# A change to a kernel

A Trainium2 kernel in raw Bass. Each change is traced through the code before it is run; then its result is given, and at the end why.

## The inputs

The reference program's inputs, by name, type and shape:

~~~text
L0_attn_hidden_states: float32 [4, 1024, 256]
L0_attn_Wq: float32 [256, 256]
L0_attn_Wk: float32 [256, 128]
L0_attn_Wv: float32 [256, 128]
L0_attn_Wo: float32 [256, 256]
L0_ffn_w1: float32 [1024, 256]
L0_ffn_b1: float32 [1024]
L0_ffn_w2: float32 [256, 1024]
L0_ffn_b2: float32 [256]
~~~

## The kernel

This version passes the check below. Parts that the changes do not touch are left out, as marked.

~~~python
from contextlib import ExitStack
import concourse.bass as bass
from concourse import mybir
F32 = mybir.dt.float32
F32R = mybir.dt.float32r
BF16 = mybir.dt.bfloat16
I32 = mybir.dt.int32
ALU = mybir.AluOpType
ACT = mybir.ActivationFunctionType
AX_X = mybir.AxisListType.X
RMAX = bass.bass_isa.ReduceOp.max
P = 128
# ... lines 13 to 19 left out
TC = CH // P
def kernel_program(nc, x, Wq, Wk, Wv, Wo, w1, b1, w2, b2, out):
    B, S, D = x.shape
    F = w1.shape[0]
    T = S // P
    NC = S // CH
    KD = D // P
    FT = F // P
    H, HD = 16, D // 16
    KVH = Wk.shape[1] // HD
    REP = H // KVH
    QT = H * HD // P
    HT = P // HD
    NQ = 4
# ... lines 34 to 39 left out
    VW = HD + 1
    assert (KD, QT, NC, T, KVH * HD) == (2, 2, 2, 8, P)
    STEPS = [(c, g, kb) for c in range(NC) for g in range(H // NQ) for kb in range(TC * (c + 1))]
    NSTEP = len(STEPS)
    NG = NC * H // NQ
    GROUP_END = [max(i for i, (c, g, _) in enumerate(STEPS) if c * (H // NQ) + g == n) for n in range(NG)]
    C1 = GROUP_END[H // NQ - 1] + 1
    NHID = 3
# ... lines 48 to 59 left out
    with ExitStack() as ctx:
# ... lines 61 to 68 left out
        before = sb("before", [P, P], BF16)
        after = sb("after", [P, P], BF16)
# ... lines 71 to 83 left out
        xn = sb("xn", [P, T, D])
# ... lines 85 to 97 left out
        def link(eng, chain, counter):
            def f(ins):
                counter[0] += 1
                ins.then_inc(chain, 1)
# ... lines 102 to 123 left out
        def set_up():
            with ExitStack() as own:
                def tile(name, shape, dt=F32):
                    return own.enter_context(nc.sbuf_tensor("s_" + name, shape, dt))
# ... lines 128 to 140 left out
                with nc.Block(no_gpsimd_drain=True) as block:
# ... lines 142 to 150 left out
                    def _(act):
# ... lines 152 to 155 left out
                        act.dma_start(xn[:, :, :], x[0].rearrange("(t p) d -> p t d", p=P)).then_inc(x_in, 16)
                        act.wait_ge(wqkv_in, 48)
                        for src, (hi, _) in w_columns():
                            act.activation(hi, src, ACT.Copy).then_inc(w_first, 1)
# ... lines 160 to 195 left out
                    def _(dve):
                        lk = link(dve, set_dve, [0])
                        for n, (nat, s) in enumerate(((w1_nat, w1_in), (w2_nat, w2_in))):
# ... lines 199 to 201 left out
                            dve.tensor_reduce(wsum[:, n, T:T + 1], wsum[:, n, 0:T], AX_X, ALU.add).then_inc(wabs_done, 1)
# ... lines 203 to 213 left out
                        def ternary(n, nat):
                            flat = nat[:, :, :].rearrange("p a n -> p (a n)")
                            lk(dve.tensor_scalar(w_tmp[:, :], flat, thr[:, n, 1:2], None, ALU.is_le))
                            ins = dve.scalar_tensor_tensor(flat, flat, thr[:, n, 0:1], w_tmp[:, :], ALU.is_ge, ALU.subtract)
                            ins.then_inc(wabs_done, 1)
# ... lines 219 to 225 left out
                        dve.tensor_reduce(bound[:, 6:8], gram[:, :].rearrange("p (m n) -> p m n", n=P), AX_X, ALU.add).then_inc(gram_sum_done, 1)
# ... lines 227 to 269 left out
        def general_path():
# ... lines 271 to 289 left out
            with ExitStack() as own:
                def tile(name, shape, dt=F32):
                    return own.enter_context(nc.sbuf_tensor("g_" + name, shape, dt))
# ... lines 293 to 298 left out
                v_sb = tile("v_sb", [P, T, KVH * VW + 32 - VW])
# ... lines 300 to 308 left out
                mean_row = tile("mean_row", [P, D])
# ... lines 310 to 322 left out
                score_row = rden_bc[:, :, :].rearrange("p a n -> p (a n)")
# ... lines 324 to 350 left out
                def row_maxima():
# ... lines 352 to 357 left out
                    with nc.Block(no_gpsimd_drain=True) as block:
                        @block.sync
                        def _(sp):
                            for i in range(NPART):
                                for g in range(H // NQ):
                                    sp.dma_start(q_stack[i * HD:(i + 1) * HD, g * NQ:(g + 1) * NQ, CH:S],
                                                 q_parts[half_rows(g), g // QT, QPART[i], CH:S]).then_inc(stack_in[1], 16)
# ... lines 365 to 385 left out
                    with nc.Fori(0, T) as t:
                        with nc.Block(no_gpsimd_drain=True) as block:
# ... lines 388 to 399 left out
                            def _(dve):
# ... lines 401 to 405 left out
                                for h in range(H):
                                    dve.wait_ge(sc_done, h + 1)
                                    ps = sc_ps[:, 2 * (h % 2):2 * (h % 2) + 2, :].rearrange("p a n -> p (a n)")
                                    dve.tensor_tensor(masked, ps, mask, ALU.add).then_inc(masked_done, 1)
# ... lines 410 to 418 left out
                            def _(act):
                                act.wait_ge(max_row_done, 1)
                                act.activation(parts[:, 0, :], aux_ps[0:H, 0, 0:P], ACT.Copy).then_inc(aux_first, 1)
# ... lines 422 to 430 left out
                DOTS_AT, RANK_AT = 6, 19
                LN_AT = 5
                def jobs_of(main, prep, prev):
# ... lines 434 to 444 left out
                    if prep:
                        s = C1 if main else 0
                        s1 = C1 if main else -7
                        at = (s, s, s + 1, s + 2) if main else (1, 2, 3, 4)
# ... lines 449 to 462 left out
                def turn(b, main, prep, prev, x_next):
# ... lines 464 to 485 left out
                    with nc.Block(no_gpsimd_drain=True) as block:
                        @block.sync
                        def _(sp):
                            def stack_q(c):
                                cs = slice(c * CH, (c + 1) * CH)
                                for i in range(NPART):
                                    for g in range(H // NQ):
                                        sp.dma_start(q_stack[i * HD:(i + 1) * HD, g * NQ:(g + 1) * NQ, cs],
                                                     q_parts[half_rows(g), g // QT, QPART[i], cs]).then_inc(stack_in[c], 16)
                            def stack_k():
                                for i in range(NPART):
                                    for g in range(H // NQ):
                                        sp.dma_start(k_stack[i * HD:(i + 1) * HD, 2 * g:2 * g + 2, :],
                                                     k_parts[g * 2 * HD:(g + 1) * 2 * HD, KPART[i], :]).then_inc(kstack_in, 16)
                            def att_group(n):
                                c, g = n // (H // NQ), n % (H // NQ)
                                sp.wait_ge(att_out, n + 1)
                                if g == 0 and (c == 1 or prev):
                                    sp.wait_ge(aux_done, 1 + [i for i, j in enumerate(jobs) if j[1] == "out_proj"][n_prev - 1 + c * TC])
                                h = g * NQ
                                for q in range(NQ):
                                    row = (h % HT + q) * HD
                                    sp.dma_start(attT[row:row + HD, h // HT, :], att_raw[32 * q:32 * q + HD, :]).then_inc(att_in, 16)
                                sp.dma_start(den[h * TC:(h + NQ) * TC, :], att_raw[HD:P:32, :]).then_inc(att_in, 16)
                            def spread_rden(n):
                                sp.wait_ge(rden_done, n + 1)
                                for m in norms[n][1]:
                                    for s in range(TC):
                                        src = rden[m * HT * TC + s:(m + 1) * HT * TC:TC, :]
                                        sp.dma_start(rden_bc[:, m, s * P:(s + 1) * P],
                                                     src.unsqueeze(1).to_broadcast([HT, HD, P])).then_inc(rden_in, 16)
                            if main:
# ... lines 518 to 524 left out
                                if prep:
                                    sp.dma_start(xn[:, :, :], x_next.rearrange("(t p) d -> p t d", p=P)).then_inc(x_in, 16)
# ... lines 527 to 537 left out
                                sp.dma_start(xn[:, 0:x_end, :], xb[:, 0:x_end, :]).then_inc(xres_in, 16)
# ... lines 539 to 546 left out
                                sp.dma_start(ob[:, 0:TC, :], xn[:, 0:TC, :]).then_inc(y_out, 16)
# ... lines 548 to 552 left out
                                if prep:
                                    sp.wait_ge(att_in, 16 * (NQ + 1) * NG)
                                else:
                                    spread_rden(own + 2)
                                    for t in range(TC, T, 2):
                                        sp.wait_ge(y_done, n_prev + t + 2)
                                        sp.dma_start(ob[:, t:t + 2, :], xn[:, t:t + 2, :]).then_inc(y_out, 16)
                                sp.wait_ge(y_out, 16 * (prev + 1 + (0 if prep else TC // 2)))
                            else:
                                sp.wait_ge(q_split, QT * NC)
                                stack_k()
                                stack_q(0)
                            if prep:
                                sp.wait_ge(hid_split_pool, (1 + main) * FT // 2)
# ... lines 567 to 569 left out
                        def _(pe):
                            def job(n, kind, *a):
# ... lines 572 to 581 left out
                                elif kind == "ffn_down":
                                    t, half = a
                                    if t >= TC:
                                        pe.wait_ge(hid_split, FT // 2)
                                        pe.wait_ge(hid_split_pool, FT // 2)
# ... lines 587 to 598 left out
                                elif kind == "transpose":
                                    k, c = a
                                    pe.wait_ge(xn_done, TC * (c + 1))
# ... lines 602 to 617 left out
                                elif kind == "mean_row":
                                    pe.wait_ge(xn_done, T)
# ... lines 620 to 679 left out
                        def _(act):
                            def job(n, kind, *a):
# ... lines 682 to 691 left out
                                elif kind == "transpose" and not main:
                                    k, c = a
                                    act.wait_ge(aux_done, n + 1)
                                    act.activation(xT_hi[:, k, c * CH:(c + 1) * CH], ps, ACT.Copy).then_inc(aux_first, 1)
                                elif kind in ("k_proj", "q_proj"):
# ... lines 697 to 701 left out
                                    act.activation(dst, ps, ACT.Copy).then_inc(aux_first, 1)
# ... lines 703 to 709 left out
                                elif kind == "score_row":
                                    act.wait_ge(aux_done, n + 1)
                                    act.activation(score_row[:, a[0] * CH:(a[0] + 1) * CH], ps, ACT.Copy).then_inc(row_done, 1)
# ... lines 713 to 750 left out
                        def _(pool):
                            def residual(t, u):
# ... lines 753 to 758 left out
                                pool.tensor_tensor(x_tile, x_tile, gate[:, t % TC, :], ALU.add).then_inc(y_done, 1)
# ... lines 760 to 769 left out
                        def _(dve):
# ... lines 771 to 779 left out
                            def job(n, kind, *a):
                                bank, before_it = bank_of[n]
                                ps = aux_ps[:, bank, :]
                                if kind == "ffn_up":
# ... lines 784 to 786 left out
                                    ins = dve.tensor_copy(h_hi[:, f, :], whole)
                                    if u % 2:
                                        ins.then_inc(hi_done, 1)
# ... lines 790 to 792 left out
                                elif kind == "ffn_down" and a[1]:
# ... lines 794 to 797 left out
                                    dve.tensor_tensor(gate[:, t % TC, :], ps[:, 0:D], b2_bc[:, :], ALU.add).then_inc(z_done, 1)
# ... lines 799 to 819 left out
                                elif kind in ("k_proj", "q_proj"):
# ... lines 821 to 825 left out
                                    ins = dve.tensor_tensor(resid[:, :], ps, part[0], ALU.subtract)
                                    ins.then_inc(aux_free[bank], 1)
                                    dve.wait_ge(aux_free[bank], before_it + 1)
                                    lk(dve.tensor_copy(part[1], resid[:, :]))
                                    ins = dve.tensor_tensor(part[2], resid[:, :], part[1], ALU.subtract)
                                    if kind == "q_proj":
                                        ins.then_inc(q_split, 1)
                                        dve.wait_ge(q_split, 1 + QT * c + a[0])
                                    else:
                                        lk(ins)
                                elif kind == "mean_row":
                                    dve.wait_ge(aux_done, n + 1)
                                    dve.tensor_scalar(mean_row[:, :], ps[:, 0:D], 1.0 / S, None, ALU.mult).then_inc(aux_free[bank], 1)
# ... lines 839 to 843 left out
                            def normalise_x(t):
                                for k in (t, t + 1):
                                    dve.tensor_scalar(xn[:, k, :], xn[:, k, :], mv[:, k, 0:1], rstd[:, k:k + 1], ALU.subtract, ALU.mult).then_inc(xn_done, 1)
                                dve.wait_ge(xn_done, t + 2)
# ... lines 848 to 856 left out
                            def token_scores():
# ... lines 858 to 867 left out
                                dve.tensor_tensor(score[:, :], score[:, :], score_t[:, :], ALU.add).then_inc(score_done, 1)
                            def rank(t):
# ... lines 870 to 872 left out
                                own, at = score[:, t:t + 1], slice(t * P, (t + 1) * P)
# ... lines 874 to 906 left out
                            for i in range(last_step + 1 if not main else NSTEP + LAG):
# ... lines 908 to 931 left out
                                if prep:
# ... lines 933 to 937 left out
                                    if S1 + RANK_AT <= i < S1 + RANK_AT + T:
                                        rank(i - S1 - RANK_AT)
                            if main:
                                for j in jobs_at(NSTEP + LAG - 0.5, 999):
                                    if j[1] == "out_proj" and j[2] == TC:
# ... lines 943 to 950 left out
                with nc.Fori(1, B - 1) as b:
                    turn(b, True, True, True, x[b + 1])
                turn(B - 1, True, False, True, None)
        (f_dve_chain, f_pool_chain, aux_done, aux_free0, aux_free1, xn_done, xsum_done, xT_first, xT_done, qk_first, q_split, k_split,
         v_init, v_done, far_done, dots_done, score_done, row_done, lm_done, sc_done, exp_done, tri_done, local_done, pv_done,
         att_out, att_in, rden_done, rden_in, attT_done, hi_done, lo_dve, lo_pool, z_done, gate_done, prod_done, y_done, xres_in, y_out,
         x_next_in, q_in0, q_in1, q_in2, k_in0, k_in1, k_in2, k_in3) = named(
            "f_dve_chain f_pool_chain aux_done aux_free0 aux_free1 xn_done xsum_done xT_first xT_done qk_first q_split k_split "
            "v_init v_done far_done dots_done score_done row_done lm_done sc_done exp_done tri_done local_done pv_done "
# ... lines 960 to 962 left out
        def fast_path():
            with ExitStack() as own:
                def tile(name, shape, dt=F32):
                    return own.enter_context(nc.sbuf_tensor("f_" + name, shape, dt))
                VP = KVH * VW + 32 - VW
                xT_hi = tile("xT_hi", [P, KD, S], F32R)
                xT_lo = tile("xT_lo", [P, KD, S], F32R)
                q_parts = tile("q_parts", [P, QT, 3, S], BF16)
                k_parts = tile("k_parts", [P, 3, S], BF16)
                q_stack = tile("q_stack", [P, QSLOTS, NQ, CH], BF16)
                k_stack = tile("k_stack", [P, KVH, S], BF16)
                v_sb = tile("v_sb", [P, 2, T, VP])
# ... lines 975 to 979 left out
                h_hi = tile("h_hi", [P, FT, CH], F32R)
                h_lo = tile("h_lo", [P, FT, CH], F32R)
                gate = tile("gate", [P, TC, D])
                x_res = tile("x_res", [P, TC, D])
                mean_row = tile("mean_row", [P, D])
                xsum = mean_row
                att_raw = tile("att_raw", [P, CH])
                attT = tile("attT", [P, QT, CH])
                den = tile("den", [P, P])
                rden_bc = tile("rden_bc", [P, QT, CH])
# ... lines 990 to 996 left out
                lm_pad = tile("lm_pad", [P, T + 2], BF16)
                score_row = rden_bc[:, :, :].rearrange("p a n -> p (a n)")
                junk = resid[:, :].bitcast(BF16)
                TOTAL = B * NSTEP
                PRE, TAIL = 24, 12
                GROUPS = H // NQ
# ... lines 1003 to 1037 stand in the diff
                    first_job[j[1:]] = n
                def jobs_at(lo, hi):
                    return [(n,) + j[1:] for n, j in enumerate(jobs) if lo <= j[0] < hi]
                bank_of, used = [], [0, 0]
                for j in jobs:
                    if j[1] == "ffn_down" and j[4]:
                        bank_of.append(bank_of[first_job[j[1:4] + (0,)]])
# ... lines 1045 to 1049 left out
                for b in range(B):
                    for c in range(NC):
                        o, chunk = b * NSTEP, b * NC + c
                        if chunk < B * NC - 1:
                            norms.append((chunk, (0, 1), GROUPS * (chunk + 1), o + RECIP_AT[c], o + SPREAD_AT[c], o + HEADS_AT[c]))
                        else:
                            e = GEND[GROUPS * chunk + 1]
                            norms.append((chunk, (0,), GROUPS * chunk + 2, e + 5, e + 6, e + 8))
                            norms.append((chunk, (1,), GROUPS * (chunk + 1), TOTAL + 3, TOTAL + 4, TOTAL + 5))
                spread_by = [16 * TC * sum(len(n[1]) for n in norms[:i + 1]) for i in range(len(norms))]
# ... lines 1060 to 1066 stand in the diff
                with nc.Block(no_gpsimd_drain=True) as block:
                    @block.sync
                    def _(sp):
                        def fill_q(n):
                            b, c, g = n // NG, n % NG // GROUPS, n % GROUPS
                            m = g // QT
                            if n >= QSLOTS:
                                sp.wait_ge(sc_done, 2 * (GEND[n - QSLOTS] + 1))
                            sp.wait_ge(q_split, QT * NC * b + QT * c + m + 1)
                            for i in range(NPART):
                                src = q_parts[half_rows(g), m, QPART[i], c * CH:(c + 1) * CH]
                                sp.dma_start(q_stack[i * HD:(i + 1) * HD, n % QSLOTS, :, :], src).then_inc(q_in[n % QSLOTS], 16)
                        def fill_k(b, g):
                            if b:
                                sp.wait_ge(sc_done, 2 * (GEND[(b - 1) * NG + GROUPS + g] + 1))
                            sp.wait_ge(k_split, NC * (b + 1))
                            for i in range(NPART):
                                src = k_parts[g * 2 * HD:(g + 1) * 2 * HD, KPART[i], :]
                                sp.dma_start(k_stack[i * HD:(i + 1) * HD, 2 * g:2 * g + 2, :], src).then_inc(k_in[g], 16)
                        def att_group(n):
                            chunk, g = n // GROUPS, n % GROUPS
                            sp.wait_ge(att_out, n + 1)
                            if g == 0 and chunk:
                                sp.wait_ge(aux_done, first_job[("out_proj", (chunk - 1) // NC, (chunk - 1) % NC * TC + TC - 1)] + 1)
                            h = g * NQ
                            for q in range(NQ):
                                row = (h % HT + q) * HD
                                sp.dma_start(attT[row:row + HD, h // HT, :], att_raw[32 * q:32 * q + HD, :]).then_inc(att_in, 16)
                            sp.dma_start(den[h * TC:(h + NQ) * TC, :], att_raw[HD:P:32, :]).then_inc(att_in, 16)
                        def spread_rden(i):
                            sp.wait_ge(rden_done, i + 1)
                            for m in norms[i][1]:
                                for q in range(TC):
                                    src = den[m * HT * TC + q:(m + 1) * HT * TC:TC, :]
                                    sp.dma_start(rden_bc[:, m, q * P:(q + 1) * P],
                                                 src.unsqueeze(1).to_broadcast([HT, HD, P])).then_inc(rden_in, 16)
                        stored = 0
                        for s in range(-PRE, TOTAL + TAIL):
                            b, i = s // NSTEP, s % NSTEP
                            if s == -14:
                                for g in range(GROUPS):
                                    fill_k(0, g)
                                    if g < QSLOTS:
                                        fill_q(g)
                            for n in range(B * NG):
# ... lines 1112 to 1119 stand in the diff
                                sp.wait_ge(xsum_done, b + 1)
                                sp.dma_start(xn[:, :, :], x[b + 1].rearrange("(t p) d -> p t d", p=P)).then_inc(x_next_in, 16)
                            for n in range(B * NG):
                                if GEND[n] + 3 == s:
                                    att_group(n)
                            for n, (_, _, _, _, at, _) in enumerate(norms):
                                if at == s:
                                    spread_rden(n)
                            for q in range(B * NC):
                                bq, c = q // NC, q % NC
                                if bq * NSTEP + XRES_AT[c] == s:
                                    sp.wait_ge(y_out, 16 * q)
                                    sp.dma_start(x_res[:, :, :], x[bq].rearrange("(t p) d -> p t d", p=P)[:, c * TC:(c + 1) * TC, :]).then_inc(xres_in, 16)
                                if q < B * NC - 1 and bq * NSTEP + STORE_AT[c] == s:
                                    sp.wait_ge(y_done, TC * (q + 1))
                                    sp.dma_start(out[bq].rearrange("(t p) d -> p t d", p=P)[:, c * TC:(c + 1) * TC, :], x_res[:, :, :]).then_inc(y_out, 16)
                        for t in range(TC):
                            sp.wait_ge(y_done, B * T - TC + t + 1)
                            sp.dma_start(out[B - 1].rearrange("(t p) d -> p t d", p=P)[:, TC + t, :], x_res[:, t, :]).then_inc(y_out, 16)
                        sp.wait_ge(y_out, 16 * (B * NC - 1 + TC))
                    @block.tensor
                    def _(pe):
                        def job(n, kind, b, *a):
                            bank, before_it = bank_of[n]
                            ps = aux_ps[:, bank, :]
                            if before_it and not (kind == "ffn_down" and a[1]):
                                pe.wait_ge(aux_free[bank], before_it)
                            if kind == "ffn_up":
# ... lines 1148 to 1154 left out
                            elif kind == "ffn_down":
                                t, half = a
                                q, chunk = t % TC, b * NC + t // TC
                                for lo in lo_done:
                                    pe.wait_ge(lo, (FT * chunk + (half + 1) * FT // 2) // 2)
                                for f in range(half * FT // 2, (half + 1) * FT // 2):
                                    for part in (h_hi, h_lo):
                                        last = pe.matmul(ps[:, 0:D], part[:, f, q * P:(q + 1) * P], w2T[:, f, :],
                                                         start=(f == 0 and part is h_hi), stop=(f == FT - 1 and part is h_lo))
                            elif kind == "out_proj":
# ... lines 1165 to 1170 left out
                            elif kind == "transpose":
                                k, c = a
                                pe.wait_ge(xn_done, T * b + TC * (c + 1))
                                for q in range(TC):
                                    last = pe.transpose(ps[:, q * P:(q + 1) * P], xn[:, c * TC + q, k * P:(k + 1) * P], ident[:, :])
                            elif kind in ("k_proj", "q_proj"):
                                m, c = a if kind == "q_proj" else (QT, a[0])
                                pe.wait_ge(xT_done, KD * NC * b + KD * (c + 1))
                                ws, xs = slice(m * P, (m + 1) * P), slice(c * CH, (c + 1) * CH)
                                mms = [(w, xp, k) for k in range(KD) for w, xp in ((wqkv_hi, xT_hi), (wqkv_hi, xT_lo), (wqkv_lo, xT_hi))]
                                for i, (w, xp, k) in enumerate(mms):
# ... lines 1182 to 1189 stand in the diff
                                                         start=(i == 0), stop=(i == len(mms) - 1))
                            elif kind == "mean_row":
                                pe.wait_ge(xsum_done, b + 1)
                                last = pe.matmul(ps[:, 0:D], ones[:, :], xsum[:, :], start=True, stop=True)
                            elif kind == "score_row":
                                pe.wait_ge(score_done, b + 1)
# ... lines 1196 to 1198 left out
                            elif kind == "dilate":
# ... lines 1200 to 1216 left out
                        def values(s):
# ... lines 1218 to 1229 left out
                            ends = [(v_sb[:, b % 2], lo, end), (v_far, end, CH)]
                            for w, first, stop in ends:
                                if first == stop:
                                    continue
                                for q in range(NQ):
                                    j = (g * NQ + q) // REP
                                    last = pe.matmul(att_ps[32 * q:32 * q + 32, n % 2, first:stop], w[:, kb, j * VW:j * VW + 32],
# ... lines 1237 to 1239 left out
                        for s in range(-PRE, TOTAL + TAIL):
                            for j in jobs_at(s - 0.5, s):
                                job(*j)
                            if 0 <= s < TOTAL:
# ... lines 1244 to 1248 left out
                            if 0 <= s < TOTAL and s % 2:
                                scores(s, 1)
                            if s % 2 and 3 <= s < TOTAL + 3:
# ... lines 1252 to 1254 left out
                    def _(act):
                        def job(n, kind, b, *a):
                            bank, before_it = bank_of[n]
                            ps = aux_ps[:, bank, :]
                            if kind == "ffn_up":
                                c, f = a
                                u = (b * NC + c) * FT + f
# ... lines 1262 to 1265 left out
                            elif kind == "transpose" and not b:
                                k, c = a
                                act.wait_ge(aux_done, n + 1)
                                act.activation(xT_hi[:, k, c * CH:(c + 1) * CH], ps, ACT.Copy).then_inc(xT_first, 1)
                            elif kind in ("k_proj", "q_proj"):
# ... lines 1271 to 1273 left out
                                if kind == "k_proj":
                                    dst = k_parts[:, 0, cs]
                                    if b and c == 0:
                                        for g in range(GROUPS):
                                            act.wait_ge(k_in[g], 16 * NPART * b)
                                else:
                                    dst = q_parts[:, a[0], 0, cs]
                                    if b:
                                        for r in range(HT // NQ):
                                            last_fill = (b - 1) * NG + c * GROUPS + a[0] * HT // NQ + r
                                            act.wait_ge(q_in[last_fill % QSLOTS], 16 * NPART * (last_fill // QSLOTS + 1))
                                act.activation(dst, ps, ACT.Copy).then_inc(qk_first, 1)
                            elif kind == "v_proj":
# ... lines 1287 to 1298 stand in the diff
                                if a[0] == 0 and b:
                                    act.wait_ge(attT_done, norm_of(NC * (b - 1), 0) + 1)
                                act.activation(score_row[:, a[0] * CH:(a[0] + 1) * CH], ps, ACT.Copy).then_inc(row_done, 1)
                                act.wait_ge(row_done, 2 * b + a[0] + 1)
                                act.sem_inc(aux_free[bank], 1)
                        def gates(chunk):
                            act.wait_ge(z_done, TC * (chunk + 1))
                            act.activation(gate[:, :, :], gate[:, :, :], ACT.Silu).then_inc(gate_done, 1)
                        def exps(s, u):
# ... lines 1308 to 1312 left out
                            act.activation(probs[:, s % NPROB, us, lo:CH], sc_ps[:, us, lo:CH], ACT.Exp,
                                           bias=shift[:, 0:1], scale=HD ** -0.5).then_inc(exp_done, 1)
                        for s in range(-PRE, TOTAL + TAIL):
# ... lines 1316 to 1319 left out
                            if 0 <= s < TOTAL:
# ... lines 1321 to 1323 left out
                            for j in jobs_at(s, s + 0.5):
                                job(*j)
                            if 0 <= s < TOTAL and s % 2:
                                exps(s, 1)
                    @block.gpsimd
                    def _(pool):
                        lk = link(pool, f_pool_chain, [0])
# ... lines 1331 to 1346 stand in the diff
                            pool.tensor_tensor(x_res[:, t % TC, :], x_res[:, t % TC, :], gate[:, t % TC, :], ALU.add).then_inc(y_done, 1)
                        def split_rest(b, c, f):
                            u = (b * NC + c) * FT + f
                            pool.wait_ge(hi_done, u // 2 + 1)
                            pool.tensor_tensor(h_lo[:, f, :], hid[:, u % NHID, :], h_hi[:, f, :].bitcast(F32),
                                               ALU.subtract).then_inc(lo_done[1], 1)
                        def causal(s):
# ... lines 1354 to 1358 left out
                                               pattern=[[0, NQ], [1, P]], channel_multiplier=-1).then_inc(tri_done, 1)
                        for s in range(-PRE, TOTAL + TAIL):
                            for when in (jobs_at(s - 0.5, s), jobs_at(s, s + 0.5)):
                                for _, kind, b, *a in when:
                                    if kind == "out_proj":
                                        residual(b, *a)
# ... lines 1365 to 1381 stand in the diff
                            for t in range(T - 1):
                                dve.tensor_scalar(near[:, t, :], before[:, :], landmark[:, t:t + 1], None, ALU.max)
                            dve.tensor_tensor(v_far[:, :, :], v_sb[:, b % 2], landmark[:, :].unsqueeze(2).to_broadcast([P, T, VP]),
                                              ALU.mult).then_inc(far_done, 1)
                            dve.wait_ge(far_done, b + 1)
                        def local(s):
# ... lines 1388 to 1393 left out
                        def job(n, kind, b, *a):
                            bank, before_it = bank_of[n]
                            ps = aux_ps[:, bank, :]
                            if kind == "ffn_up":
                                c, f = a
                                u = (b * NC + c) * FT + f
                                dve.wait_ge(aux_free[bank], before_it + 1)
                                ins = dve.tensor_copy(h_hi[:, f, :], hid[:, u % NHID, :])
                                if u % 2:
                                    ins.then_inc(hi_done, 1)
                                else:
                                    lk(ins)
                                    dve.tensor_tensor(h_lo[:, f, :], hid[:, u % NHID, :], h_hi[:, f, :].bitcast(F32),
                                                      ALU.subtract).then_inc(lo_done[0], 1)
                            elif kind == "ffn_down" and a[1]:
# ... lines 1409 to 1413 left out
                                dve.tensor_tensor(gate[:, t % TC, :], ps[:, 0:D], b2_bc[:, :], ALU.add).then_inc(z_done, 1)
                                dve.wait_ge(z_done, tile_no + 1)
                                dve.sem_inc(aux_free[bank], 1)
                            elif kind == "out_proj":
# ... lines 1418 to 1436 left out
                            elif kind in ("k_proj", "q_proj"):
                                c = a[-1]
                                order = c if kind == "k_proj" else NC + c * QT + a[0]
                                part = [(k_parts[:, r, c * CH:(c + 1) * CH] if kind == "k_proj" else
                                         q_parts[:, a[0], r, c * CH:(c + 1) * CH]) for r in range(3)]
                                dve.wait_ge(qk_first, (QT + 1) * NC * b + order + 1)
# ... lines 1443 to 1445 left out
                                split, count_to = (k_split, NC * b + c + 1) if kind == "k_proj" else (q_split, QT * NC * b + c * QT + a[0] + 1)
                                dve.tensor_tensor(part[2], resid[:, :], part[1], ALU.subtract).then_inc(split, 1)
                                dve.wait_ge(split, count_to)
                            elif kind == "mean_row":
                                dve.wait_ge(aux_done, n + 1)
                                dve.tensor_scalar(mean_row[:, :], ps[:, 0:D], 1.0 / S, None, ALU.mult).then_inc(aux_free[bank], 1)
# ... lines 1452 to 1456 left out
                        def normalise_x(t):
                            for k in (t, t + 1):
                                dve.tensor_scalar(xn[:, k, :], xn[:, k, :], mv[:, k, 0:1], rstd[:, k:k + 1], ALU.subtract, ALU.mult).then_inc(xn_done, 1)
# ... lines 1460 to 1464 left out
                        def token_scores(b):
# ... lines 1466 to 1477 left out
                            dve.tensor_tensor(score[:, :], score[:, :], score_t[:, :], ALU.add).then_inc(score_done, 1)
                        def rank(b, t):
# ... lines 1480 to 1482 left out
                            mine, at = score[:, t:t + 1], slice(t * P, (t + 1) * P)
# ... lines 1484 to 1575 left out
~~~

## The check

Each version is built for the chip and then run in the instruction-level simulator with its race detector on. The run must end, and the outputs must be finite and agree with the reference within bounds. A version can fail by a data race, a semaphore race, a deadlock, NaN or inf, wrong values, a read of memory that it has not written, or a refusal by the build. The simulator fills memory that was never written with NaN and refuses most reads of bytes that still belong to an earlier tile.

## Change 1, to the kernel above

~~~diff
--- before.py
+++ after.py
@@ -1003,35 +1003,36 @@
                 GEND = [b * NSTEP + e for b in range(B) for e in GROUP_END]
                 TRIS = [sum(has_tri(i % NSTEP) for i in range(s + 1)) for s in range(TOTAL)]
                 LOCALS = [sum(has_local(i % NSTEP) for i in range(s + 1)) for s in range(TOTAL)]
-                LN_AT, NORMAL_AT, DOTS_AT, TOKEN_AT, RANK_AT = 5, 10, 20, 24, 32
-                RECIP_AT, SPREAD_AT, HEADS_AT = (20, 52), (21, 53), (25, 56)
-                XRES_AT, STORE_AT = (14, 46), (32, 60)
+                LN_AT, NORMAL_AT, SUM_AT, DOTS_AT, TOKEN_AT, RANK_AT = 5, 10, 11, 22, 26, 28
+                RECIP_AT, SPREAD_AT, HEADS_AT = (20, 52), (21, 53), (23, 56)
+                XRES_AT, STORE_AT = (16, 32), (29, 62)
+                FILL_K_AT = (40, 41, 42, 48)
+                UP_AT = (5.5, 19.5)
                 jobs = []
                 for b in range(B):
                     o, p = b * NSTEP, (b - 1) * NSTEP
                     if b:
-                        jobs += [(p + 16, "mean_row", b)]
-                        jobs += [(p + at, "transpose", b, n % KD, n // KD) for n, at in enumerate((19, 19, 20, 21))]
-                        jobs += [(p + 22 + c, "k_proj", b, c) for c in range(NC)]
-                        jobs += [(p + at, "q_proj", b, n % QT, n // QT) for n, at in enumerate((24, 26, 29, 31))]
-                        jobs += [(p + 30, "score_row", b, i) for i in range(2)]
-                        jobs += [(p + 41, "dilate", b)]
-                        jobs += [(p + 42, "v_proj", b, i) for i in range(2)]
-                        jobs += [(p + 43.5, "ffn_up", b, 0, f) for f in range(FT)]
+                        jobs += [(p + 19, "mean_row", b)]
+                        jobs += [(p + at, "transpose", b, n % KD, n // KD) for n, at in enumerate((20, 20, 21, 21))]
+                        jobs += [(p + 27, "score_row", b, i) for i in range(2)]
+                        jobs += [(p + 36 + c, "k_proj", b, c) for c in range(NC)]
+                        jobs += [(p + 38 + m, "q_proj", b, m, 0) for m in range(QT)]
+                        jobs += [(p + 39, "dilate", b)]
+                        jobs += [(p + 40 + 2 * i, "v_proj", b, i) for i in range(T // 2)]
                     else:
                         jobs += [(-24, "mean_row", b)]
                         jobs += [(-23 + n, "transpose", b, n % KD, n // KD) for n in range(KD * NC)]
                         jobs += [(-19, "k_proj", b, c) for c in range(NC)]
-                        jobs += [(-18 + n, "q_proj", b, n % QT, n // QT) for n in range(QT * NC)]
+                        jobs += [(-18 + m, "q_proj", b, m, 0) for m in range(QT)]
                         jobs += [(-14, "score_row", b, i) for i in range(2)]
-                        jobs += [(-13, "v_proj", b, i) for i in range(2)]
-                        jobs += [(-8.5, "ffn_up", b, 0, f) for f in range(FT)]
+                        jobs += [(-13, "v_proj", b, i) for i in range(T // 2)]
                         jobs += [(0, "dilate", b)]
-                    jobs += [(o + 10 + i, "ffn_down", b, i // 2, i % 2) for i in range(2 * TC)]
-                    jobs += [(o + 17.5, "ffn_up", b, 1, f) for f in range(FT)]
-                    jobs += [(o + 27 + t, "out_proj", b, t) for t in range(TC)]
-                    jobs += [(o + 34 + i, "ffn_down", b, TC + i // 2, i % 2) for i in range(2 * TC)]
-                    jobs += [(o + (57 + t // 2), "out_proj", b, TC + t) for t in range(TC)]
+                    jobs += [(o + 1 + 2 * m, "q_proj", b, m, 1) for m in range(QT)]
+                    jobs += [(o + at, "ffn_up", b, c, f) for c, at in enumerate(UP_AT) for f in range(FT)]
+                    jobs += [(o + 12 + i, "ffn_down", b, i // 2, i % 2) for i in range(2 * TC)]
+                    jobs += [(o + 24 + t, "out_proj", b, t) for t in range(TC)]
+                    jobs += [(o + 28 + i, "ffn_down", b, TC + i // 2, i % 2) for i in range(2 * TC)]
+                    jobs += [(o + 57 + t, "out_proj", b, TC + t) for t in range(TC)]
                 jobs.sort(key=lambda j: j[0])
                 first_job = {}
                 for n, j in enumerate(jobs):
@@ -1060,7 +1061,8 @@
                 def norm_of(chunk, k):
                     return max(i for i, n in enumerate(norms) if n[0] == chunk and k >= n[1][0])
                 def gates_at(s):
-                    return [b * NC + c for b in range(B) for c, at in enumerate((17.5, 43.5)) if b * NSTEP + at == s]
+                    return [b * NC + c for b in range(B) for c, at in enumerate((UP_AT[1], NSTEP + UP_AT[0] if b + 1 < B else 39.5))
+                            if b * NSTEP + at == s]
                 def group_of(s):
                     c, g, _ = STEPS[s % NSTEP]
                     return s // NSTEP * NG + c * GROUPS + g
@@ -1112,8 +1114,9 @@
                                 if GEND[n] + 1 == s:
                                     if n + QSLOTS < B * NG:
                                         fill_q(n + QSLOTS)
-                                    if n % NG >= GROUPS and b < B and n // NG + 1 < B:
-                                        fill_k(n // NG + 1, n % GROUPS)
+                            for g, at in enumerate(FILL_K_AT):
+                                if s >= 0 and i == at % NSTEP and 0 < s // NSTEP + (at < NSTEP) < B:
+                                    fill_k(s // NSTEP + (at < NSTEP), g)
                             if 0 <= s < TOTAL and i == 0 and b + 1 < B:
                                 sp.wait_ge(aux_done, first_job[("transpose", b, KD - 1, NC - 1)] + 1)
                                 sp.wait_ge(dots_done, T * (b + 1))
@@ -1182,8 +1185,8 @@
                                     last = pe.matmul(ps, w[:, k, ws], xp[:, k, xs], start=(i == 0), stop=(i == len(mms) - 1))
                             elif kind == "v_proj":
                                 pe.wait_ge(xT_done, KD * NC * (b + 1))
-                                for q in range(TC):
-                                    t = a[0] * TC + q
+                                for q in range(2):
+                                    t = a[0] * 2 + q
                                     mms = [(xp, w, k) for k in range(KD) for xp, w in ((xT_hi, wqkv_hi), (xT_lo, wqkv_hi), (xT_hi, wqkv_lo))]
                                     for i, (xp, w, k) in enumerate(mms):
                                         last = pe.matmul(ps[:, q * P:(q + 1) * P], xp[:, k, t * P:(t + 1) * P], w[:, k, D + P:NW],
@@ -1287,12 +1290,10 @@
                                 act.wait_ge(aux_done, n + 1)
                                 if not b:
                                     act.wait_ge(v_init, 1)
-                                for q in range(TC):
-                                    t = a[0] * TC + q
-                                    last = act.activation(v_sb[:, b % 2, t, 0:KVH * VW].rearrange("p (j w) -> p j w", w=VW)[:, :, 0:HD],
-                                                          ps[:, q * P:(q + 1) * P].rearrange("p (j d) -> p j d", d=HD), ACT.Copy)
-                                last.then_inc(v_done, 1)
-                                act.wait_ge(v_done, 2 * b + a[0] + 1)
+                                t = a[0] * 2
+                                act.activation(v_sb[:, b % 2, t:t + 2, 0:KVH * VW].rearrange("p t (j w) -> p t j w", w=VW)[:, :, :, 0:HD],
+                                               ps[:, 0:2 * P].rearrange("p (t j d) -> p t j d", t=2, d=HD), ACT.Copy).then_inc(v_done, 1)
+                                act.wait_ge(v_done, T // 2 * b + a[0] + 1)
                                 act.sem_inc(aux_free[bank], 1)
                             elif kind == "score_row":
                                 act.wait_ge(aux_done, n + 1)
@@ -1331,16 +1332,15 @@
                         lk(pool.memset(v_sb[:, :, :, :], 0.0))
                         pool.memset(v_sb[:, :, :, 0:KVH * VW].rearrange("p a t (j w) -> p (a t) j w", w=VW)[:, :, :, HD:VW],
                                     1.0).then_inc(v_init, 1)
-                        def token_sum(b):
-                            if b:
+                        def token_sum(b, t):
+                            if b and t == 1:
                                 pool.wait_ge(aux_done, first_job[("mean_row", b - 1)] + 1)
-                            for t in range(1, T):
-                                pool.wait_ge(xn_done, T * b + t + 1)
-                                ins = pool.tensor_tensor(xsum[:, :], xn[:, 0, :] if t == 1 else xsum[:, :], xn[:, t, :], ALU.add)
-                                if t < T - 1:
-                                    lk(ins)
-                                else:
-                                    ins.then_inc(xsum_done, 1)
+                            pool.wait_ge(xn_done, T * b + t + 1)
+                            ins = pool.tensor_tensor(xsum[:, :], xn[:, 0, :] if t == 1 else xsum[:, :], xn[:, t, :], ALU.add)
+                            if t < T - 1:
+                                lk(ins)
+                            else:
+                                ins.then_inc(xsum_done, 1)
                         def residual(b, t):
                             pool.wait_ge(xres_in, 16 * (b * NC + t // TC + 1))
                             pool.wait_ge(prod_done, b * T + t + 1)
@@ -1365,17 +1365,18 @@
                                     if kind == "ffn_up" and a[1] % 2:
                                         split_rest(b, *a)
                             if s == -PRE:
-                                token_sum(0)
+                                for t in range(1, T):
+                                    token_sum(0, t)
                             if 0 <= s < TOTAL:
-                                if s % NSTEP == NORMAL_AT + 4 and s // NSTEP + 1 < B:
-                                    token_sum(s // NSTEP + 1)
                                 if has_tri(s % NSTEP):
                                     causal(s)
+                                if 1 <= s % NSTEP - SUM_AT + 1 < T and s // NSTEP + 1 < B:
+                                    token_sum(s // NSTEP + 1, s % NSTEP - SUM_AT + 1)
                     @block.vector
                     def _(dve):
                         lk = link(dve, f_dve_chain, [0])
                         def commit(b):
-                            dve.wait_ge(v_done, 2 * (b + 1))
+                            dve.wait_ge(v_done, T // 2 * (b + 1))
                             if b:
                                 dve.wait_ge(pv_done, b * NSTEP - 2)
                                 dve.wait_ge(local_done, LOCALS[b * NSTEP - 1])
~~~

### Trace

1. The diff, hunk by hunk.
   - Schedule constants: new `SUM_AT`, `FILL_K_AT`, `UP_AT`; moved DOTS, TOKEN, RANK, HEADS, XRES and STORE.
   - Job list: chunk 1's `q_proj` moves to `o + 1 + 2 * m`, `v_proj` becomes T // 2 jobs, `ffn_up` and `ffn_down` move, and the last `out_proj` set becomes `o + 57 + t`.
   - `gates_at`: new times from `UP_AT`.
   - SP: `fill_k` runs by `FILL_K_AT` (`k_stack`, `k_in`).
   - PE `v_proj`: two token tiles per job (`aux_ps`).
   - ACT `v_proj`: one activation per job, `v_done` counted by T // 2.
   - Pool: `token_sum(b, t)` spread over steps (`xsum`, `xsum_done`).
   - DVE `commit`: `v_done` threshold.

2. Sizes. The assert gives NC = 2, T = 8, QT = 2, KD = 2, hence TC = 4. `STEPS` has 4 groups × 4 plus 4 groups × 8, so NSTEP = 48. `GROUP_END` is 3, 7, 11, 15, 23, 31, 39, 47. NG = 8, GROUPS = 4, `PRE, TAIL = 24, 12`.

3. `v_proj`. Does the new indexing cover all tiles? `t = a[0] * 2 + q` with a[0] = 0..3 gives tiles 0..7. Each tile writes 128 fp32 columns of one bank, 256 in all, under the 512 limit. Each tile's group finishes before the next begins, so a later `start` that clears the bank's bits, as the Trainium skill's PSUM page states, harms no open sum. ACT copies `ps[:, 0:2 * P]` into `v_sb[:, b % 2, t:t + 2, ...]`, with both views ordered (t, j, d): 2 × KVH × HD = 256 elements. ACT may read PSUM and write SBUF. `v_done` gains 4 per batch. ACT waits for `T // 2 * b + a[0] + 1` and `commit` waits for 4(b + 1). These agree.

4. `token_sum`. The guard gives t = (s % 48) − 10, so steps 11..17 issue t = 1..7. Each waits `xn_done` for T·b + t + 1, and the chain links t = 1..6. The body of `link`, past its `then_inc`, is left out. `xsum_done` rises once, at t = 7, and `mean_row` at p + 19 waits for it. Can t = 1 overwrite the aliased `mean_row` while the dots of the previous batch read it? The reload of `xn` waits `dots_done` for T·(b + 1), the new x is normalised from that load, and `xn_done` follows. The normalising wait on the load is left out; the printed part shows no break.

5. `score_row` aliases `rden_bc`. The spread is at 21, its heads at 23, and the ACT copy at 27 waits `attT_done` for `norm_of(NC * (b - 1), 0) + 1`, the chunk-0 norm of the previous batch. Ranking takes 28..35 and the next spread is at 53. SP waits `rden_done` there, whose reciprocal is queued on DVE after the ranks. `dilate` at 39 follows the last rank at 35. No conflict appears in the printed lines.

6. q and k. `qk_first` expects k0, k1, q00, q01, q10, q11 within a batch. The jobs run at p + 36, 37, 38, 39, then o + 1 and o + 3, which is that order. Chunk 1's first fill, n = 4, cannot come before step 4 unless QSLOTS exceeds 4, and `fill_q` waits `q_split` in any case. QSLOTS is left out.
   `fill_k`: at s = 40, 41, 42 the batch is s // 48 + 1, with g = 0, 1, 2. At i = 0 of the next batch g = 3 is filled, waiting for the scores of step 47. Every g is filled once per batch, and at s = TOTAL the bound `< B` excludes it.

7. FFN and residual order. At step 19, half 1 of `ffn_down` for t = 3 belongs to batch b, and `mean_row` of b + 1 is inserted later, so the stable sort puts it second. At o + 12 the previous batch's `out_proj` t = 7 precedes `ffn_down` (0, 0). `gates_at` gives 19.5 after downs 12..19, and 53.5 (39.5 in the last batch) after downs 28..35, before `out_proj` at 57. The `x_res` load at 16 follows the store at 62 − 48 = 14, and the load at 32 follows the store at 29; both wait `y_out`.

8. The end of the schedule. Is every job inside the loops? PE, ACT and Pool all run `range(-PRE, TOTAL + TAIL)`, whose last s is TOTAL + 11. The Pool loop looks up `jobs_at(s - 0.5, s)` and `jobs_at(s, s + 0.5)`, and the filter is `lo <= j[0] < hi`. The last value of j[0] reached is therefore below TOTAL + 11.5.
   For b = B − 1, o = TOTAL − 48. The jobs `o + 57 + t` fall at TOTAL + 9, + 10, + 11 and + 12. The fourth, `out_proj` for t = 7, lies outside. The old `57 + t // 2` ended at TOTAL + 10. `PRE, TAIL` stands unchanged above the diff.

9. Does anything else issue that job? Pool calls `residual(b, *a)` only inside that loop, and its printed end goes straight to `@block.vector`. `residual` holds the printed `.then_inc(y_done, 1)`. It is called for 8 tiles in each earlier batch and for 7 in the last, so `y_done` stops at 8B − 1. PE is likewise limited by its `range`, with `@block.scalar` material following.

10. Who waits for the missing increment? SP's tail loop has `sp.wait_ge(y_done, B * T - TC + t + 1)`. For t = 0, 1, 2 it needs 8B − 3, 8B − 2 and 8B − 1, which are met. For t = 3 it needs 8B, which is never reached. The last store and the following `sp.wait_ge(y_out, 16 * (B * NC - 1 + TC))` never run. This happens for any B and on every schedule of the fast path.

11. Weighing. The value, count and alias checks close as far as the lines show. The certain fault is the `out_proj` at TOTAL + 12, dropped because TAIL is still 12, which leaves SP waiting for `y_done` = 8B. A race in unseen lines is only possible. The forecast is a hang at the end of the fast path, given that the check runs that path.

Verdict before the run: it deadlocks (chance of passing: 4 in 100).

### Result

The version deadlocked.

~~~text
DeadlockException: Deadlock detected!
simulate(): machine quiescent with 5 timeline(s) still parked — deadlock:
  The program has branches, so an instruction said to be still to come may never run.
  Core 0: SP is stuck at I-8746 (DMACopy, kernel.py:1141): y_done (Sem155) is 31 and must be >= 32. Everything found on this core that adds to it has run; PL I-15121 (TensorTensor, kernel.py:1347) is the last in program order.
  Core 0: PL is stuck at I-16914 (EventSemaphore, just after kernel.py:1347): barrier_Pool_Activation_PE_DVE_SP_gather (Sem96) is 3 and must be >= 4. SP I-16912 (EventSemaphore, just after kernel.py:1141) would add 1, but comes 3 instructions after I-8746, where SP is stuck.
  Core 0: PE is stuck at I-16909 (EventSemaphore): barrier_Pool_Activation_PE_DVE_SP_release (Sem97) is 0 and must be >= 1. PL I-16915 (EventSemaphore, just after kernel.py:1347) would add 4, but comes 1 instruction after I-16914, where PL is stuck.
  Core 0: ACT is stuck at I-16907 (EventSemaphore): barrier_Pool_Activation_PE_DVE_SP_release (Sem97) is 0 and must be >= 1. PL I-16915 (EventSemaphore, just after kernel.py:1347) would add 4, but comes 1 instruction after I-16914, where PL is stuck.
  Core 0: DVE is stuck at I-16911 (EventSemaphore): barrier_Pool_Activation_PE_DVE_SP_release (Sem97) is 0 and must be >= 1. PL I-16915 (EventSemaphore, just after kernel.py:1347) would add 4, but comes 1 instruction after I-16914, where PL is stuck.
~~~

## Trying a fix

Steps 8 to 10 of the trace found it. The message's `y_done` of 31 against 32 is step 10's 8B − 1 against 8B, with B = 4. SP's parked store is the t = 3 one; the other four timelines stand at the closing barrier that SP never joins.

~~~diff
--- before.py
+++ after.py
@@ -999,5 +999,5 @@
                 junk = resid[:, :].bitcast(BF16)
                 TOTAL = B * NSTEP
-                PRE, TAIL = 24, 12
+                PRE, TAIL = 24, 13
                 GROUPS = H // NQ
                 GEND = [b * NSTEP + e for b in range(B) for e in GROUP_END]
~~~

With `TAIL` at 13 the last step is TOTAL + 12, whose window from s to s + 0.5 takes the eighth `out_proj`; `y_done` can then reach 32. The left-out DVE loop likely shares the range. In the printed loops the added step adds no fill, load or norm: their times and bounds exclude it. The failed run had passed everything else to the closing barrier, so only a late race or wrong values could remain. Chance of passing: 90 in 100.

The patched version passed the check.

The run confirms that one more step suffices: the last `out_proj` is issued and the store that SP held back can go; the patched version was not run on a chip. The patch cures the fault and keeps every slot that the change chose. The pass bears out the guess that the left-out DVE loop handles that job too. Until then a second stall in that newly issued job was also possible, besides the late race or wrong values that the try named. Restoring `57 + t // 2` would also fit, but takes back a line of the change.

## Why change 1 failed

The rule comes from the code: a job is issued only if its slot falls inside the windows of the loops that look it up, and one past their end is dropped with no message. Before the change `57 + t // 2` protected these lines, since it ended at TOTAL + 10.

A chip would hang too (not run): the Trainium skill's page on debugging hangs lists unsatisfiable semaphore waits as a cause.

The trace in hindsight. The forecast was right, and steps 8 to 10 decided it. The result settles the proviso in step 11, that the check runs the fast path, and supports step 9's reading that nothing else makes up the missing increment. Step 5's ranking steps 28..35 rest on a DVE loop left out in the fast path, step 4's order of load and normalising on a wait left out, and in step 6 the step of chunk 1's first fill on an unprinted QSLOTS. The patched version keeps these parts and passed, so no second fault showed there in the simulator.

To carry over. When a change moves jobs in a schedule like this one, or moves the bounds of the loops that look them up, compare the first batch's earliest slot and the last batch's latest slot with the range of every loop that issues the jobs. A job outside that range is dropped silently, and a wait that needs its increment then never passes.
